# A change to a kernel

A Trainium2 kernel in raw Bass. Each change is traced through the code before it is run; then its result is given, and at the end why.

## The inputs

From the reference program:

~~~python
kernel_name = 'mk_audio_tower_d2_tok_audfeat1024_r4_2c8c79'
~~~

The reference program's inputs, by name, type and shape:

~~~text
x: float32 [16, 256, 256]
L0_attn_Wq: float32 [16, 16, 256]
L0_attn_bq: float32 [16, 16]
L0_attn_Wk: float32 [16, 16, 256]
L0_attn_bk: float32 [16, 16]
L0_attn_Wv: float32 [16, 16, 256]
L0_attn_bv: float32 [16, 16]
L0_ffn_gate_w: bfloat16 [32, 256]
L0_ffn_bias: float32 [32]
L0_ffn_W1: bfloat16 [32, 256, 128]
L0_ffn_W3: bfloat16 [32, 256, 128]
L0_ffn_W2: bfloat16 [32, 128, 256]
L0_ffn_sw1: bfloat16 [128, 256]
L0_ffn_sw3: bfloat16 [128, 256]
L0_ffn_sw2: bfloat16 [256, 128]
L1_attn_Qw: float32 [256, 256]
L1_attn_Kw: float32 [256, 256]
L1_attn_Vw: float32 [256, 256]
L1_ffn_router_w: float32 [8, 256]
L1_ffn_w1: float32 [8, 256, 1024]
L1_ffn_w2: float32 [8, 1024, 256]
~~~

## The kernel

This version passes the check below. Parts that the changes do not touch are left out, as marked.

~~~python
from contextlib import ExitStack
import concourse.bass as bass
from concourse import mybir
ALU = mybir.AluOpType
ACT = mybir.ActivationFunctionType
AX = mybir.AxisListType
F32 = mybir.dt.float32
F32R = mybir.dt.float32r
BF16 = mybir.dt.bfloat16
U32 = mybir.dt.uint32
I32 = mybir.dt.int32
P = 128
TILES = 16
D = 256
KD = D // P
TOKENS = TILES * P
HEADS, HEAD = 16, 16
GROUPS = 4
E0, K0, CAP0, I0 = 32, 4, 256, 128
# ... lines 20 to 28 left out
        self.nc, self.made, self.half = nc, {}, ""
# ... lines 30 to 36 left out
        self.made, self.half = {}, "_2"
# ... lines 38 to 41 left out
        self.par = const % 2
    def lap(self):
        return self.const // 2 if self.loop is None else self.loop + self.const // 2
    def made(self, eng, sem, per=1, n=None):
        eng.wait_ge(sem, self.t * per + (per if n is None else n))
    def before(self, eng, sem, back, per=1, n=None):
        if self.const >= back:
            eng.wait_ge(sem, (self.t - back) * per + (per if n is None else n))
        else:
            assert self.loop is None
# ... lines 52 to 57 left out
    def at(loop, const):
        def tile_at(lag):
            c = const - lag
            if loop is None and not 0 <= c < tiles:
                return None
            return Tile(loop, c)
        return tile_at
# ... lines 65 to 71 left out
def settle(eng, sem):
    eng.sem_inc(sem, 1)
def bc(ap, shape):
    return ap.to_broadcast(shape)
# ... lines 76 to 78 left out
        self.S = Sems(nc)
    def sb(self, name, shape, dt, ctx=None):
        return (ctx or self.ctx).enter_context(self.nc.sbuf_tensor(name, shape, dt))
def allocate(k):
    nc, sb = k.nc, k.sb
    k.psum = k.ctx.enter_context(nc.psum_tensor("psum", [P, 8, 512], F32))
    k.bank = [k.psum[:, i] for i in range(8)]
    k.h = sb("residual", [P, TILES, D], F32)
    k.ident = sb("ident", [P, P], F32)
    k.ident_bf = sb("ident_bf", [P, P], BF16)
    k.causal = sb("causal", [P, P], BF16)
    k.before = sb("before", [P, P], BF16)
    k.ones_bf = sb("ones_bf", [P, P], BF16)
    k.zeros = sb("zeros", [P, D], F32)
    k.nhalf = sb("nhalf", [P, 1], F32)
    k.parity = sb("parity", [P, 2], F32)
# ... lines 95 to 100 left out
    k.stats = sb("stats", [P, 2, 6], F32)
    k.agg = sb("agg", [P, 2, 2], F32)
    k.eps = sb("eps", [P, 2], F32)
    k.mv = sb("mv", [P, TILES, 2], F32)
    k.rstd = sb("rstd", [P, TILES], F32)
# ... lines 106 to 109 left out
    k.gate = sb("gate", [P, KD, E0], F32)
    k.gate_bf = sb("gate_bf", [P, KD, E0], BF16)
    k.bias = sb("bias", [P, E0], F32)
    k.router = sb("router", [P, KD, E1], F32)
    k.count0 = sb("count0", [P, 2, E0], BF16)
    k.count1 = sb("count1", [P, E1], BF16)
    k.first_ctx = ExitStack()
    k.zhi, k.zlo = (sb(n, [P, KD, TOKENS], F32R, k.first_ctx) for n in ("zhi", "zlo"))
    k.table0 = nc.dram_tensor("table0", (E0 * CAP0 + P, 2), U32).ap()
# ... lines 119 to 122 left out
def setup(k):
    nc, S, io = k.nc, k.S, k.io
    n0, n1 = (E0 * CAP0 + P) // P, (E1 * STRIDE1 + P) // P
    with ExitStack() as ctx:
# ... lines 127 to 135 left out
        def _(sp):
            def zeros(rows, sem):
                view = rows.rearrange("(c p) d -> p c d", p=P)
# ... lines 139 to 157 left out
        def _(act):
# ... lines 159 to 167 left out
        def _(pool):
            pool.memset(k.ident[:], 0.0).then_inc(S("filled"), 1)
            pool.memset(k.causal[:], 0.0).then_inc(S("filled"), 1)
            pool.memset(k.ones_bf[:], 1.0).then_inc(S("filled"), 1)
# ... lines 172 to 191 left out
        def _(dve):
# ... lines 193 to 201 left out
            dve.tensor_scalar(init0[:, :, 0], low0[:], float(TOKENS), None, ALU.add).then_inc(S("init_made"), 1)
            dve.tensor_scalar(init1[:, :, 0], low1[:], float(TOKENS), None, ALU.add).then_inc(S("init_made"), 1)
            dve.tensor_scalar(k.parity[:, 0:1], k.parity_i[:, 0:1], -1.0, 1.0, ALU.mult, ALU.add).then_inc(S("init_made"), 1)
            dve.tensor_copy(k.parity[:, 1:2], k.parity_i[:, 1:2]).then_inc(S("init_made"), 1)
# ... lines 206 to 209 left out
def token_attention(k):
    nc, S = k.nc, k.S
    with ExitStack() as ctx:
        sb = lambda n, s, d: k.sb("ta_" + n, s, d, ctx)
        bank = k.bank
        xin, xT = sb("xin", [P, 2, D], F32), sb("xT", [P, 2, KD, P], F32)
        mx, shift = sb("mx", [P, 2], F32), sb("shift", [P, 2], F32)
        probs, total, recip = sb("probs", [P, 2, P], F32), sb("total", [P, 2], F32), sb("recip", [P, 2], F32)
        pT = sb("pT", [P, 2, P], F32)
        scale = D ** -0.5
        block = ctx.enter_context(nc.Block())
        DEPTH, FIRST = 3, 6
        @block.sync
        def _(sp):
            def body(at):
                if t := at(0):
                    t.before(sp, S("ta_xT_turned"), 2)
                    sp.dma_start(xin[:, t.par], k.io["x"][t.t, ::2, :]).then_inc(S(f"ta_xin{t.par}"), 16)
            steps(sp, body, TILES, DEPTH, FIRST)
        @block.tensor
        def _(pe):
            def body(at):
                if t := at(0):
                    pe.wait_ge(S(f"ta_xin{t.par}"), t.lap() * 16 + 16)
                    t.before(pe, S("ta_xT"), 2)
                    for c in range(KD):
                        mm = pe.transpose(bank[t.par][:, c * P:(c + 1) * P], xin[:, t.par, c * P:(c + 1) * P], k.ident[:])
                    mm.then_inc(S("ta_xT_turned"), 1)
                if t := at(1):
                    t.made(pe, S("ta_xT"))
                    t.before(pe, S("ta_probs"), 2)
                    for c in range(KD):
                        mm = pe.matmul(bank[2 + t.par][:, 0:P], xT[:, t.par, c], xT[:, t.par, c], start=c == 0, stop=c == KD - 1)
                    mm.then_inc(S("ta_scores"), 1)
                if t := at(2):
                    t.made(pe, S("ta_probs"))
                    t.before(pe, S("ta_pT"), 2)
                    pe.transpose(bank[4 + t.par][:, 0:P], probs[:, t.par], k.ident[:]).then_inc(S("ta_pT_turned"), 1)
                if t := at(3):
                    t.made(pe, S("ta_pT"))
                    t.before(pe, S("ta_h"), 2)
                    pe.matmul(bank[6 + t.par][:, 0:D], pT[:, t.par], k.h[:, t.t, :], start=True, stop=True).then_inc(S("ta_out"), 1)
            steps(pe, body, TILES, DEPTH, FIRST)
        @block.scalar
        def _(act):
            act.preload_act_table(ACT.Exp)
            def body(at):
                if t := at(0):
                    t.made(act, S("ta_xT_turned"))
                    t.before(act, S("ta_scores"), 2)
                    act.copy(xT[:, t.par].rearrange("p c q -> p (c q)"), bank[t.par][:, 0:D]).then_inc(S("ta_xT"), 1)
                if t := at(1):
                    t.made(act, S("ta_shift"))
                    t.before(act, S("ta_pT_turned"), 2)
                    act.activation(probs[:, t.par], bank[2 + t.par][:, 0:P], ACT.Exp, bias=shift[:, t.par:t.par + 1],
                                   scale=scale, accum_out=total[:, t.par:t.par + 1]).then_inc(S("ta_probs"), 1)
            steps(act, body, TILES, DEPTH, FIRST)
        @block.vector
        def _(dve):
            def body(at):
                if t := at(3):
                    t.made(dve, S("ta_probs"))
                    t.before(dve, S("ta_h"), 2)
                    dve.reciprocal(recip[:, t.par:t.par + 1], total[:, t.par:t.par + 1]).then_inc(S("ta_recip"), 1)
                if t := at(1):
                    t.made(dve, S("ta_scores"))
                    t.before(dve, S("ta_shift"), 2)
                    dve.tensor_reduce(mx[:, t.par:t.par + 1], bank[2 + t.par][:, 0:P], AX.X, ALU.max).then_inc(S("ta_max"), 1)
                if t := at(3):
                    t.made(dve, S("ta_recip"))
                    t.made(dve, S("ta_out"))
                    dve.tensor_scalar(k.h[:, t.t, :], bank[6 + t.par][:, 0:D], recip[:, t.par:t.par + 1], None,
                                      ALU.mult).then_inc(S("ta_h"), 1)
                if t := at(1):
                    t.made(dve, S("ta_max"))
                    t.before(dve, S("ta_probs"), 2)
                    dve.tensor_scalar(shift[:, t.par:t.par + 1], mx[:, t.par:t.par + 1], -scale, None,
                                      ALU.mult).then_inc(S("ta_shift"), 1)
                if t := at(3):
                    t.made(dve, S("ta_h"))
                    settle(dve, S("settled_dve"))
                    dve.bn_stats(k.stats[:, t.par], k.h[:, t.t, :]).then_inc(S("ta_stats"), 1)
# ... lines 292 to 295 left out
                if t := at(3):
                    t.made(dve, S("ta_stats"))
                    settle(dve, S("settled_dve"))
                    dve.bn_aggr(k.agg[:, t.par], k.stats[:, t.par]).then_inc(S("ta_mv"), 1)
                    t.made(dve, S("ta_mv"))
                    dve.tensor_tensor(k.mv[:, t.t, :], k.agg[:, t.par], k.eps[:], ALU.add).then_inc(S("ta_ve"), 1)
            steps(dve, body, TILES, DEPTH, FIRST)
        @block.gpsimd
        def _(pool):
            with pool.Fori(0, TILES) as t:
                pool.wait_ge(S("ta_ve"), t + 1)
                pool.tensor_tensor(k.rstd[:, bass.ds(t, 1)], k.mv[:, t, 1:2], k.nhalf[:], ALU.pow)
def head_attention(k):
    nc, S = k.nc, k.S
    with ExitStack() as ctx:
        sb = lambda n, s, d: k.sb("ha_" + n, s, d, ctx)
        bank = k.bank
        z, zT = sb("z", [P, 2, D], F32), sb("zT", [P, 2, KD, P], F32)
        q = [sb(f"q{o}", [P, 2, 2, P], F32) for o in range(2)]
# ... lines 315 to 321 stand in the diff
        z2, z2T = sb("z2", [P, 2, D], F32), sb("z2T", [P, 2, KD, P], F32)
        eg, s1 = sb("eg", [P, 2, E0], F32), sb("s1", [P, 2, E0], F32)
        gate, biased = sb("gate", [P, 2, E0], F32), sb("biased", [P, 2, E0], F32)
        top, topi = sb("top", [P, 2, 8], F32), sb("topi", [P, 2, 8], U32)
        choice = sb("choice", [P, 2, K0], F32)
        onehot, picked = sb("onehot", [P, 2, K0, E0], F32), sb("picked", [P, 2, K0, E0], F32)
        ranked = sb("ranked", [P, 2, K0, E0], F32)
        chosen = sb("chosen", [P, 2, E0], BF16)
        w, wsum, wr = sb("w", [P, 2, K0], F32), sb("wsum", [P, 2, 2], F32), sb("wr", [P, 2, 1], F32)
        rank, kept = sb("rank", [P, 2, K0], F32), sb("kept", [P, 2, K0], F32)
        slot, slot2 = sb("slot", [P, 2, K0], F32), sb("slot2", [P, 2, K0], F32)
# ... lines 333 to 339 stand in the diff
        @block.tensor
        def _(pe):
# ... lines 342 to 350 stand in the diff
                rows = slice(32 * g, 32 * g + 32)
                for n in range(4):
                    mm = pe.matmul(b[:, n * P:(n + 1) * P], q[n % 2][rows, t.par, n // 2], kT[rows, t.par, n // 2],
                                   start=n == 0, stop=False, skip_group_check=True)
                mm = pe.matmul(b[:].rearrange("p (n q) -> p n q", n=4), k.ident_bf[:], bc(k.causal[:].unsqueeze(1), [P, 4, P]),
                               start=False, stop=True, skip_group_check=True)
                mm.then_inc(S("ha_scores"), 1)
            def turn_probs(t, g):
                t.made(pe, S("ha_probs"), 4, g + 1)
# ... lines 360 to 363 left out
                for n in range(4):
                    c = (4 * g + n) * P
                    mm = pe.transpose(bank[B_PT + g % 2][:, n * P:(n + 1) * P], probs[:, t.par, c:c + P], k.ident[:])
                mm.then_inc(S("ha_pT_turned"), 1)
            def weigh(t, g):
                t.made(pe, S("ha_pT"), 4, g + 1)
                if g == 0:
                    t.made(pe, S("ha_v"))
                    t.before(pe, S("ha_o"), 1)
                for n in range(4):
                    head = 8 * (n // 2) + 2 * g + n % 2
                    mm = pe.matmul(bank[B_O][:, head * (HEAD + 1):(head + 1) * (HEAD + 1)], pT[:, g, n * P:(n + 1) * P],
# ... lines 376 to 382 stand in the diff
                    turn_probs(p, 0)
# ... lines 384 to 390 stand in the diff
                if s:
# ... lines 392 to 412 stand in the diff
                                           start=d == 0, stop=d == KD - 1)
                    mm.then_inc(S("ha_q_projected"), 1)
                if s:
                    scores(s, 2)
                if p:
                    turn_probs(p, 2)
                    weigh(p, 1)
                if f:
                    f.before(pe, S("ha_v"), 1)
                    for c in range(2):
                        for d in range(KD):
                            pe.matmul(bank[B_KV][:, c * P:(c + 1) * P], wk[:, d, c * P:(c + 1) * P], zT[:, f.par, d],
                                      start=d == 0, stop=d == KD - 1)
# ... lines 426 to 452 stand in the diff
            act.preload_act_table(ACT.Exp)
            def copy_probs(t, g):
                t.made(act, S("ha_pT_turned"), 4, g + 1)
# ... lines 456 to 484 stand in the diff
                    exponentials(s, 2)
                if f:
                    f.made(act, S("ha_kv_projected"))
                    f.before(act, S("ha_scores"), 2, 4)
# ... lines 489 to 506 stand in the diff
            for par in range(2):
                dve.memset(v[:, par, :, HEAD:HEAD + 1], 1.0)
                for c in range(2):
# ... lines 510 to 527 stand in the diff
                dve.tensor_scalar(s1[:, r.par], eg[:, r.par], 1.0, None, ALU.add).then_inc(S("r0_s1"), 1)
                yield
                r.made(dve, S("r0_s1"))
                dve.reciprocal(gate[:, r.par], s1[:, r.par]).then_inc(S("r0_gate"), 1)
                yield
                r.made(dve, S("r0_gate"))
                dve.tensor_tensor(biased[:, r.par], gate[:, r.par], k.bias[:], ALU.add).then_inc(S("r0_biased"), 1)
                yield
                r.made(dve, S("r0_biased"))
                settle(dve, S("settled_dve"))
                dve.max(top[:, r.par], biased[:, r.par]).then_inc(S("r0_top"), 1)
                yield
                r.made(dve, S("r0_top"))
                settle(dve, S("settled_dve"))
                dve.max_index(topi[:, r.par], top[:, r.par], biased[:, r.par]).then_inc(S("r0_topi"), 1)
                yield
                r.made(dve, S("r0_topi"))
                dve.tensor_copy(choice[:, r.par], topi[:, r.par, 0:K0]).then_inc(S("r0_choice"), 1)
                yield
                r.made(dve, S("r0_choice"))
                dve.tensor_tensor(onehot[:, r.par], bc(k.iota_e[:].unsqueeze(1), [P, K0, E0]),
                                  bc(choice[:, r.par].unsqueeze(2), [P, K0, E0]), ALU.is_equal).then_inc(S("r0_onehot"), 1)
                yield
                r.made(dve, S("r0_onehot"))
                with nc.allow_low_precision("counts of 0 and 1"):
                    dve.tensor_reduce(chosen[:, r.par], onehot[:, r.par].rearrange("p n e -> p e n"), AX.X,
                                      ALU.add).then_inc(S("r0_chosen"), 1)
                yield
            def weights(w_):
                par = w_.par
                w_.made(dve, S("r0_ranks"))
                dve.tensor_tensor(ranked[:, par], onehot[:, par],
                                  bc(bank[B_Q][:, 2 * E0 + D:3 * E0 + D].unsqueeze(1), [P, K0, E0]), ALU.mult
                                  ).then_inc(S("r0_ranked"), 1)
                dve.tensor_tensor(picked[:, par], onehot[:, par], bc(gate[:, par].unsqueeze(1), [P, K0, E0]), ALU.mult
                                  ).then_inc(S("r0_picked"), 1)
                dve.tensor_tensor(k.count0[:, 1 - par], k.count0[:, par], chosen[:, par], ALU.add).then_inc(S("r0_counted"), 1)
                yield
                w_.made(dve, S("r0_ranked"))
                dve.tensor_reduce(rank[:, par], ranked[:, par], AX.X, ALU.add).then_inc(S("r0_rank"), 1)
                w_.made(dve, S("r0_picked"))
                dve.tensor_reduce(w[:, par], picked[:, par], AX.X, ALU.add).then_inc(S("r0_w"), 1)
                yield
                w_.made(dve, S("r0_rank"))
                dve.tensor_scalar(kept[:, par], rank[:, par], float(CAP0), None, ALU.is_lt).then_inc(S("r0_kept"), 1)
                dve.scalar_tensor_tensor(slot[:, par], choice[:, par], float(CAP0), rank[:, par], ALU.mult, ALU.add
                                         ).then_inc(S("r0_slot"), 1)
                w_.made(dve, S("r0_w"))
                dve.tensor_reduce(wsum[:, par, 0:1], w[:, par], AX.X, ALU.add).then_inc(S("r0_wsum"), 1)
                yield
                w_.made(dve, S("r0_slot"))
                w_.made(dve, S("r0_kept"))
                dve.scalar_tensor_tensor(slot2[:, par], slot[:, par], k.trash0[:, 0:1], kept[:, par], ALU.subtract,
                                         ALU.mult).then_inc(S("r0_slot2"), 1)
                w_.made(dve, S("r0_wsum"))
                dve.tensor_scalar(wsum[:, par, 1:2], wsum[:, par, 0:1], 1e-12, None, ALU.max).then_inc(S("r0_clipped"), 1)
                yield
                w_.made(dve, S("r0_slot2"))
                if w_.const >= 2:
                    dve.wait_ge(S(f"r0_scattered{par}"), w_.lap() * 16 * K0)
                dve.tensor_scalar(to[:, par], slot2[:, par], k.trash0[:, 0:1], None, ALU.add).then_inc(S("r0_to"), 1)
                w_.made(dve, S("r0_clipped"))
                dve.reciprocal(wr[:, par], wsum[:, par, 1:2]).then_inc(S("r0_wr"), 1)
                dve.tensor_copy(pay[:, par, :, 0], bc(k.ids[:, bass.ds(w_.t, 1)], [P, K0])).then_inc(S("r0_pay"), 1)
                yield
                w_.made(dve, S("r0_wr"))
# ... lines 594 to 690 stand in the diff
            for par in range(2):
                sp.wait_ge(S(f"r0_stored{par}"), 16 * TILES // 2)
def first_mixture(k):
    nc, S = k.nc, k.S
    TURN, SC = 4, CAP0 // P
    SG = 512 // P
    with ExitStack() as ctx:
        sb = lambda n, s, d: k.sb("m0_" + n, s, d, ctx)
        bank = k.bank
# ... lines 700 to 710 left out
        xh, xl = sb("xh", [P, 2, KD, CAP0], F32R), sb("xl", [P, 2, KD, CAP0], F32R)
        sg, hf = sb("sg", [P, 2, CAP0], F32), sb("hf", [P, 2, CAP0], F32)
        hh, hl = sb("hh", [P, 2, CAP0], F32R), sb("hl", [P, 2, CAP0], F32R)
# ... lines 714 to 721 left out
        def _(sp):
# ... lines 723 to 727 left out
            def weights(e, u):
                sp.dma_start(raw[:, u], k.io["moe0"][e]).then_inc(S(f"m0_raw{u}"), 16)
# ... lines 730 to 751 left out
        def _(pool):
            pool.wait_ge(S("m0_listed"), 2)
            count = pool.value_load(turns[0:1, 0:1], min_val=1, max_val=E0 // TURN)
            def gather(v, u):
                for c in range(SC):
                    pool.indirect_dma_start(out=x[:, u, c, :], out_offset=None, in_=k.z0,
                                            in_offset=bass.IndirectOffsetOnAxis(ap=slots[:, v, c, 0:1], axis=0)
# ... lines 759 to 785 left out
        def _(pe):
            pe.matmul(bank[B_C][:, 0:E0], k.ones_bf[:], k.count0[:, 0], start=True, stop=True).then_inc(S("m0_counted"), 1)
# ... lines 788 to 841 left out
        def _(act):
# ... lines 843 to 850 left out
            with act.Fori(0, count) as i:
                for pair in range(TURN // 2):
# ... lines 853 to 859 left out
                    for m, u, v in both:
                        act.wait_ge(S("m0_y"), m + 1)
                        act.wait_ge(S(f"m0_slots{v}"), i * 16 + 16)
                        for c in range(SC):
                            act.activation(yw[:, v, c], bank[B_Y + u][:, c * D:(c + 1) * D], ACT.Copy,
                                           scale=slots[:, v, c, 1:2].bitcast(F32)).then_inc(S("m0_y_weighted"), 1)
        @block.vector
        def _(dve):
# ... lines 868 to 929 left out
def last_attention(k):
    nc, S = k.nc, k.S
    with ExitStack() as ctx:
        sb = lambda n, s, d: k.sb("la_" + n, s, d, ctx)
        bank = k.bank
# ... lines 935 to 937 left out
        mx, shift = sb("mx", [P, 2], F32), sb("shift", [P, 2], F32)
        probs, total, recip = sb("probs", [P, 2, P], F32), sb("total", [P, 2], F32), sb("recip", [P, 2], F32)
# ... lines 940 to 947 left out
        chosen, both = sb("chosen", [P, 2, E1], BF16), sb("both", [P, E1], BF16)
# ... lines 949 to 951 left out
        to, pay = sb("to", [P, 2, K1], U32), sb("pay", [P, 2, K1, 2], U32)
        B_ZT, B_QK, B_V, B_S, B_PT, B_O, B_Z3T, B_R = range(8)
        LOGITS, RANKS = slice(0, 2 * E1), slice(2 * E1, 4 * E1)
        DEPTH, FIRST = 5, 8
        scale = D ** -0.5
# ... lines 957 to 960 left out
        def _(sp):
            def body(at):
                if a := at(0):
                    a.before(sp, S("la_added"), 2)
                    sp.dma_start(ac[:, a.par], k.acc[bass.ts(a.t, P), :]).then_inc(S(f"la_ac{a.par}"), 16)
                if r := at(4):
                    r.made(sp, S("la_z3"))
                    sp.dma_start(k.z1[bass.ts(r.t, P), :], z3[:, r.par]).then_inc(S(f"la_stored{r.par}"), 16)
                    r.made(sp, S("la_base"))
                    sp.dma_start(k.out[bass.ts(r.t, P), :], base[:, r.par]).then_inc(S(f"la_out{r.par}"), 16)
# ... lines 971 to 975 left out
        def _(pe):
            def body(at):
                f, s, p, r, w_ = (at(n) for n in range(1, 6))
# ... lines 979 to 1037 left out
        def _(act):
# ... lines 1039 to 1065 left out
        def _(dve):
            dve.memset(k.count1[:], 0.0).then_inc(S("la_set"), 1)
            dve.wait_ge(S("la_set"), 1)
            def norm(t, tag, stats, agg):
                t.made(dve, S(f"la_{tag}"))
                settle(dve, S("settled_dve"))
                dve.bn_stats(stats[:, t.par], k.h[:, t.t, :]).then_inc(S(f"la_{tag}_stats"), 1)
                yield
                t.made(dve, S(f"la_{tag}_stats"))
                settle(dve, S("settled_dve"))
                dve.bn_aggr(agg[:, t.par], stats[:, t.par]).then_inc(S(f"la_{tag}_mv"), 1)
                yield
                t.made(dve, S(f"la_{tag}_mv"))
                dve.tensor_tensor(k.mv[:, t.t, :], agg[:, t.par], k.eps[:], ALU.add
                                  ).then_inc(S(f"la_{tag}_ve"), 1)
                yield
            def route(rr):
# ... lines 1083 to 1113 left out
            def weights(ww):
# ... lines 1115 to 1148 left out
            def body(at):
                a, f, s, p, r, w_ = (at(n) for n in range(6))
                rr, ww = pair(r), pair(w_)
                small = weights(ww) if ww else iter(())
# ... lines 1153 to 1213 left out
        def _(pool):
            def body(at):
                a, p, r, ww = at(0), at(3), at(4), pair(at(5))
                if r:
                    r.made(pool, S("la_z3"))
                    if r.const >= 2:
                        pool.wait_ge(S(f"la_out{r.par}"), r.lap() * 16)
                    pool.tensor_tensor(base[:, r.par], k.h[:, r.t, :], z3[:, r.par], ALU.add).then_inc(S("la_base"), 1)
                for t, tag, made in ((a, "added", "a"), (p, "h", "h")):
                    if t:
                        t.made(pool, S(f"la_{tag}_ve"))
                        pool.tensor_tensor(k.rstd[:, bass.ds(t.t, 1)], k.mv[:, t.t, 1:2], k.nhalf[:], ALU.pow
                                           ).then_inc(S(f"la_{made}_rstd"), 1)
                if ww:
                    ww.made(pool, S("r1_to"))
                    ww.made(pool, S("r1_pay"), 2)
                    settle(pool, S("settled_pool"))
                    for t in range(2):
                        for n in range(K1):
                            pool.indirect_dma_start(out=k.table1, out_offset=bass.IndirectOffsetOnAxis(ap=to[:, t, n:n + 1], axis=0),
                                                    in_=pay[:, t, n, :], in_offset=None, bounds_check=E1 * STRIDE1 - 1,
                                                    oob_is_err=False).then_inc(S("r1_scattered"), 16)
            steps(pool, body, TILES, DEPTH, FIRST)
            pool.wait_ge(S("r1_scattered"), 16 * K1 * TILES)
def second_mixture(k):
    nc, S = k.nc, k.S
# ... lines 1240 to 1244 left out
    with ExitStack() as ctx:
        sb = lambda n, s, d: k.sb("m1_" + n, s, d, ctx)
        bank = k.bank
# ... lines 1248 to 1260 left out
        DEPTH, FIRST = 1, 2
# ... lines 1262 to 1268 left out
        def _(sp):
            def body(at):
                if x_ := at(0):
                    x_.before(sp, S("m1_w1_lo"), 1)
                    sp.dma_start(raw[0][:], k.io["w1"][x_.t]).then_inc(S("m1_raw1"), 16)
                    if x_.const >= 2:
                        sp.wait_ge(S("m1_added"), (x_.t - 1) * ALL)
                    sp.dma_start(slots[:, x_.par], table_rows[x_.t]).then_inc(S(f"m1_slots{x_.par}"), 16)
                    x_.before(sp, S("m1_w2_lo"), 1)
                    sp.dma_start(raw[1][:], k.io["w2"][x_.t]).then_inc(S("m1_raw2"), 16)
            steps(sp, body, E1, DEPTH, FIRST)
        @block.gpsimd
        def _(pool):
            def body(at):
                x_, c_ = at(0), at(1)
                if x_:
                    pool.wait_ge(S(f"m1_slots{x_.par}"), x_.lap() * 16 + 16)
                    x_.before(pool, S("m1_x_turned"), 2, ROUNDS)
                    settle(pool, S("settled_pool"))
                    for c in range(SC):
                        n = rows(c)
                        pool.indirect_dma_start(out=x[0:n, x_.par, c, :], out_offset=None, in_=k.z1,
                                                in_offset=bass.IndirectOffsetOnAxis(ap=slots[0:n, x_.par, c, 0:1], axis=0)
                                                ).then_inc(S(f"m1_x{x_.par}"), 16)
                if c_:
                    for c in range(SC):
                        n = rows(c)
                        c_.made(pool, S("m1_y_weighted"), SC, c + 1)
                        if c == 0:
                            c_.before(pool, S("m1_added"), 1, ALL)
                        settle(pool, S("settled_pool"))
                        pool.indirect_dma_start(out=k.out, out_offset=bass.IndirectOffsetOnAxis(ap=slots[0:n, c_.par, c, 0:1], axis=0),
                                                in_=yw[0:n, c, :], in_offset=None, compute_op=ALU.add
                                                ).then_inc(S("m1_added"), 16)
# ... lines 1303 to 1351 left out
            def body(at):
                x_, c_ = at(0), at(1)
                if c_:
                    hidden(c_)
                for c in range(SC):
                    if c_:
                        output(c_, c)
                    if x_ and c < ROUNDS:
                        turn(x_, c)
# ... lines 1361 to 1408 left out
            def body(at):
                x_, c_ = at(0), at(1)
                if c_:
                    for f in range(FC1):
                        c_.made(dve, S("m1_hh"), FC1, f + 1)
                        dve.tensor_tensor(hl[:, f], hf[:, f % 2], hh[:, f].bitcast(F32), ALU.subtract
                                          ).then_inc(S("m1_hl"), 1)
                        if f == 1:
                            lower(c_, 2)
                for c in range(SC):
                    if c == 0 and x_:
                        lower(x_, 1)
                    if c_:
                        weigh(c_, c)
                    if x_ and c < ROUNDS:
                        x_.made(dve, S("m1_xh"), ROUNDS, c + 1)
                        (to, held), (part, _) = turned(c, xl, c % 2), turned(c, xh, c % 2)
                        dve.tensor_tensor(to, held, part.bitcast(F32), ALU.subtract).then_inc(S("m1_xl"), 1)
# ... lines 1427 to 1472 left out
~~~

## The check

Each version is built for the chip and then run in the instruction-level simulator with its race detector on. The run must end, and the outputs must be finite and agree with the reference within bounds. A version can fail by a data race, a semaphore race, a deadlock, NaN or inf, wrong values, a read of memory that it has not written, or a refusal by the build. The simulator fills memory that was never written with NaN and refuses most reads of bytes that still belong to an earlier tile.

## Change 1, to the kernel above

~~~diff
--- before.py
+++ after.py
@@ -315,7 +315,7 @@
         kT = sb("kT", [P, 2, 2, P], F32)
         v = sb("v", [P, 2, HEADS, HEAD + 1], F32)
         bqm = sb("bqm", [P, 2, 2], F32)
-        mx = sb("mx", [P, 2, HEADS], F32)
+        mx, shift = sb("mx", [P, 2, HEADS], F32), sb("shift", [P, 2, HEADS], F32)
         probs = sb("probs", [P, 2, HEADS * P], F32)
         pT = sb("pT", [P, GROUPS, 4 * P], F32)
         recip, o = sb("recip", [P, 2, HEADS, 1], F32), sb("o", [P, 2, D], F32)
@@ -333,7 +333,7 @@
         to = sb("to", [P, 2, K0], U32)
         pay = sb("pay", [P, 2, K0, 2], U32)
         B_ZT, B_Q, B_S, B_PT, B_O, B_KV = 0, 1, 2, 4, 6, 7
-        DEPTH, FIRST = 4, 6
+        DEPTH, FIRST = 5, 8
         scale = HEAD ** -0.5
         wq, wk, wv = (k.wqkv[:, n] for n in range(3))
         block = ctx.enter_context(nc.Block())
@@ -342,9 +342,9 @@
             def scores(t, g):
                 b = bank[B_S + g % 2]
                 if g >= 2:
-                    t.made(pe, S("ha_centred"), 4, g - 1)
+                    t.made(pe, S("ha_probs"), 4, g - 1)
                 else:
-                    t.before(pe, S("ha_centred"), 1, 4, g + 3)
+                    t.before(pe, S("ha_probs"), 1, 4, g + 3)
                 if g == 0:
                     t.made(pe, S("ha_q"), 2)
                     t.made(pe, S("ha_k"), 2)
@@ -376,7 +376,7 @@
                                    v[:, t.par, head], start=True, stop=True)
                 mm.then_inc(S("ha_out"), 1)
             def body(at):
-                f, s, p, r, w_ = (at(n) for n in range(5))
+                e, f, s, p, r, c_ = (at(n) for n in range(6))
                 if s:
                     scores(s, 0)
                 if p:
@@ -384,7 +384,8 @@
                 if f:
                     f.made(pe, S("ha_z"))
                     f.before(pe, S("ha_zT"), 1)
-                    f.before(pe, S("r0_hi"), 4)
+                    if c_:
+                        c_.made(pe, S("r0_hi"))
                     for c in range(KD):
                         mm = pe.transpose(bank[B_ZT][:, c * P:(c + 1) * P], z[:, f.par, c * P:(c + 1) * P], k.ident[:])
                     mm.then_inc(S("ha_zT_turned"), 1)
@@ -392,21 +393,11 @@
                     scores(s, 1)
                 if p:
                     turn_probs(p, 1)
-                if r:
-                    r.made(pe, S("r0_z2"))
-                    r.before(pe, S("r0_hi"), 1)
-                    if f:
-                        f.made(pe, S("ha_zT"))
-                    for c in range(KD):
-                        mm = pe.transpose(bank[B_ZT][:, c * P:(c + 1) * P], z2[:, r.par, c * P:(c + 1) * P], k.ident[:])
-                    mm.then_inc(S("r0_z2T_turned"), 1)
-                if p:
                     weigh(p, 0)
                 if f:
                     f.made(pe, S("ha_zT"))
-                    f.before(pe, S("ha_q"), 1, 2)
-                    if w_:
-                        w_.made(pe, S("r0_ranked"))
+                    if c_:
+                        c_.made(pe, S("r0_eg"))
                     for c in range(2):
                         for d in range(KD):
                             mm = pe.matmul(bank[B_Q][:, c * P:(c + 1) * P], wq[:, d, c * P:(c + 1) * P], zT[:, f.par, d],
@@ -426,27 +417,37 @@
                     for d in range(KD):
                         mm = pe.matmul(bank[B_KV][:, D:2 * D], zT[:, f.par, d], wv[:, d], start=d == 0, stop=d == KD - 1)
                     mm.then_inc(S("ha_kv_projected"), 1)
-                if r:
-                    r.made(pe, S("r0_z2T"))
-                    if w_:
-                        w_.made(pe, S("r0_ranked"))
+                if c_:
+                    c_.made(pe, S("r0_chosen"))
+                    c_.before(pe, S("r0_counted"), 1)
                     if f:
                         f.made(pe, S("ha_q"), 2)
-                    for d in range(KD):
-                        mm = pe.matmul(bank[B_Q][:, D:D + E0], z2T[:, r.par, d], k.gate[:, d], start=d == 0, stop=d == KD - 1)
-                    mm.then_inc(S("r0_logits"), 1)
+                    pe.matmul(bank[B_Q][:, 2 * E0 + D:3 * E0 + D], k.before[:], chosen[:, c_.par], start=True, stop=False)
+                    pe.matmul(bank[B_Q][:, 2 * E0 + D:3 * E0 + D], k.ones_bf[:], k.count0[:, c_.par],
+                              start=False, stop=True).then_inc(S("r0_ranks"), 1)
                 if s:
                     scores(s, 3)
                 if p:
                     turn_probs(p, 3)
                     weigh(p, 2)
+                if r:
+                    r.made(pe, S("r0_z2"))
+                    if f:
+                        f.made(pe, S("ha_zT"))
+                    for c in range(KD):
+                        mm = pe.transpose(bank[B_ZT][:, c * P:(c + 1) * P], z2[:, r.par, c * P:(c + 1) * P], k.ident[:])
+                    mm.then_inc(S("r0_z2T_turned"), 1)
+                if p:
                     weigh(p, 3)
                 if r:
-                    r.made(pe, S("r0_chosen"))
-                    r.before(pe, S("r0_counted"), 1)
-                    pe.matmul(bank[B_Q][:, 2 * E0 + D:3 * E0 + D], k.before[:], chosen[:, r.par], start=True, stop=False)
-                    pe.matmul(bank[B_Q][:, 2 * E0 + D:3 * E0 + D], k.ones_bf[:], k.count0[:, r.par],
-                              start=False, stop=True).then_inc(S("r0_ranks"), 1)
+                    r.made(pe, S("r0_z2T"))
+                    if f:
+                        f.made(pe, S("ha_q"), 2)
+                    if c_:
+                        c_.made(pe, S("r0_ranked"))
+                    for d in range(KD):
+                        mm = pe.matmul(bank[B_Q][:, D:D + E0], z2T[:, r.par, d], k.gate[:, d], start=d == 0, stop=d == KD - 1)
+                    mm.then_inc(S("r0_logits"), 1)
             steps(pe, body, TILES, DEPTH, FIRST)
         @block.scalar
         def _(act):
@@ -456,29 +457,27 @@
                 t.before(act, S("ha_out"), 1, 4, g + 1)
                 act.copy(pT[:, g], bank[B_PT + g % 2][:]).then_inc(S("ha_pT"), 1)
             def exponentials(t, g):
-                c = slice(4 * g * P, 4 * (g + 1) * P)
-                t.made(act, S("ha_centred"), 4, g + 1)
-                act.activation(probs[:, t.par, c], probs[:, t.par, c], ACT.Exp, scale=scale).then_inc(S("ha_probs"), 1)
-            def body(at):
-                f, s, p, r = (at(n) for n in range(4))
+                t.made(act, S("ha_shift"), 4, g + 1)
+                t.before(act, S("ha_pT_turned"), 2, 4, g + 1)
+                for n in range(4):
+                    c = 4 * g + n
+                    e_ = act.activation(probs[:, t.par, c * P:(c + 1) * P], bank[B_S + g % 2][:, n * P:(n + 1) * P], ACT.Exp,
+                                        bias=shift[:, t.par, c:c + 1], scale=scale)
+                e_.then_inc(S("ha_probs"), 1)
+            def body(at):
+                e, f, s, p, r, c_ = (at(n) for n in range(6))
                 if p:
                     copy_probs(p, 0)
-                if s:
-                    exponentials(s, 0)
                 if f:
                     f.made(act, S("ha_zT_turned"))
                     f.before(act, S("ha_kv_projected"), 2)
                     act.copy(zT[:, f.par].rearrange("p c q -> p (c q)"), bank[B_ZT][:, 0:D]).then_inc(S("ha_zT"), 1)
+                if s:
+                    exponentials(s, 0)
                 if p:
                     copy_probs(p, 1)
                 if s:
                     exponentials(s, 1)
-                if r:
-                    r.made(act, S("r0_z2T_turned"))
-                    r.before(act, S("r0_lo"), 2)
-                    act.copy(z2T[:, r.par].rearrange("p c q -> p (c q)"), bank[B_ZT][:, 0:D]).then_inc(S("r0_z2T"), 1)
-                    act.copy(k.zhi[:, :, bass.ts(r.t, P)], bank[B_ZT][:, 0:D].rearrange("p (c q) -> p c q", c=KD)
-                             ).then_inc(S("r0_hi"), 1)
                 if p:
                     copy_probs(p, 2)
                 if s:
@@ -489,18 +488,24 @@
                     for c in range(2):
                         act.activation(kT[:, f.par, c], bank[B_KV][:, c * P:(c + 1) * P], ACT.Identity,
                                        bias=k.bqk[:, 1, c:c + 1]).then_inc(S("ha_k"), 1)
-                if r:
-                    r.made(act, S("r0_logits"))
-                    r.before(act, S("r0_s1"), 2)
-                    act.activation(eg[:, r.par], bank[B_Q][:, D:D + E0], ACT.Exp, scale=-1.0).then_inc(S("r0_eg"), 1)
                 if p:
                     copy_probs(p, 3)
+                if r:
+                    r.made(act, S("r0_z2T_turned"))
+                    r.before(act, S("r0_lo"), 2)
+                    act.copy(z2T[:, r.par].rearrange("p c q -> p (c q)"), bank[B_ZT][:, 0:D]).then_inc(S("r0_z2T"), 1)
+                    act.copy(k.zhi[:, :, bass.ts(r.t, P)], bank[B_ZT][:, 0:D].rearrange("p (c q) -> p c q", c=KD)
+                             ).then_inc(S("r0_hi"), 1)
                 if s:
                     exponentials(s, 3)
                 if f:
                     f.before(act, S("ha_out"), 2, 4)
                     act.copy(v[:, f.par, :, 0:HEAD], bank[B_KV][:, D:2 * D].rearrange("p (h e) -> p h e", h=HEADS)
                              ).then_inc(S("ha_v"), 1)
+                if r:
+                    r.made(act, S("r0_logits"))
+                    r.before(act, S("r0_s1"), 2)
+                    act.activation(eg[:, r.par], bank[B_Q][:, D:D + E0], ACT.Exp, scale=-1.0).then_inc(S("r0_eg"), 1)
             steps(act, body, TILES, DEPTH, FIRST)
         @block.vector
         def _(dve):
@@ -510,18 +515,16 @@
                     dve.tensor_scalar(bqm[:, par, c:c + 1], k.bqk[:, 0, c:c + 1], k.parity[:, par:par + 1], None, ALU.mult)
             dve.memset(k.count0[:, 0], 0.0).then_inc(S("ha_set"), 1)
             dve.wait_ge(S("ha_set"), 1)
-            def centre(t, g):
-                c = 4 * g
-                view = bank[B_S + g % 2][:].rearrange("p (n q) -> p n q", n=4)
+            def shifts(t, g):
+                c = slice(4 * g, 4 * g + 4)
                 t.made(dve, S("ha_scores"), 4, g + 1)
-                t.before(dve, S("ha_centred"), 2, 4, g + 1)
-                dve.tensor_reduce(mx[:, t.par, c:c + 4], view, AX.X, ALU.max).then_inc(S("ha_max"), 1)
+                t.before(dve, S("ha_shift"), 2, 4, g + 1)
+                dve.tensor_reduce(mx[:, t.par, c], bank[B_S + g % 2][:].rearrange("p (n q) -> p n q", n=4), AX.X, ALU.max
+                                  ).then_inc(S("ha_max"), 1)
                 yield
                 t.made(dve, S("ha_max"), 4, g + 1)
-                t.before(dve, S("ha_pT_turned"), 2, 4, g + 1)
-                dve.tensor_tensor(probs[:, t.par, c * P:(c + 4) * P].rearrange("p (n q) -> p n q", n=4), view,
-                                  bc(mx[:, t.par, c:c + 4].unsqueeze(2), [P, 4, P]), ALU.subtract
-                                  ).then_inc(S("ha_centred"), 1)
+                t.before(dve, S("ha_probs"), 2, 4, g + 1)
+                dve.tensor_scalar(shift[:, t.par, c], mx[:, t.par, c], -scale, None, ALU.mult).then_inc(S("ha_shift"), 1)
                 yield
             def route(r):
                 r.made(dve, S("r0_eg"))
@@ -594,97 +597,113 @@
                 dve.scalar_tensor_tensor(pay[:, par, :, 1].bitcast(F32), w[:, par], wr[:, par], kept[:, par], ALU.mult,
                                          ALU.mult).then_inc(S("r0_pay"), 1)
                 yield
-            def body(at):
-                f, s, p, r, w_ = (at(n) for n in range(5))
-                small = iter(())
+            def norm(p):
+                par = p.par
+                view = bank[B_O][:, 0:HEADS * (HEAD + 1)].rearrange("p (h e) -> p h e", h=HEADS)
+                p.made(dve, S("ha_out"), 4)
+                dve.reciprocal(recip[:, par], view[:, :, HEAD:HEAD + 1]).then_inc(S("ha_recip"), 1)
+                yield
+                p.made(dve, S("ha_recip"))
+                dve.tensor_tensor(o[:, par].rearrange("p (h e) -> p h e", h=HEADS), view[:, :, 0:HEAD],
+                                  bc(recip[:, par], [P, HEADS, HEAD]), ALU.mult).then_inc(S("ha_o"), 1)
+                yield
+                p.made(dve, S("ha_o"))
+                p.made(dve, S("ha_bv"))
+                dve.tensor_tensor(k.h[:, p.t, :], k.h[:, p.t, :], o[:, par], ALU.add).then_inc(S("ha_h"), 1)
+                yield
+                p.made(dve, S("ha_h"))
+                settle(dve, S("settled_dve"))
+                dve.bn_stats(k.stats[:, par], k.h[:, p.t, :]).then_inc(S("ha_stats"), 1)
+                yield
+                p.made(dve, S("ha_stats"))
+                settle(dve, S("settled_dve"))
+                dve.bn_aggr(k.agg[:, par], k.stats[:, par]).then_inc(S("ha_mv"), 1)
+                yield
+                p.made(dve, S("ha_mv"))
+                dve.tensor_tensor(k.mv[:, p.t, :], k.agg[:, par], k.eps[:], ALU.add).then_inc(S("ha_ve"), 1)
+                yield
+            def body(at):
+                e, f, s, p, r, c_ = (at(n) for n in range(6))
+                norming = norm(r) if r else iter(())
+                routing = route(c_) if c_ else iter(())
+                weighing = weights(c_) if c_ else iter(())
+                shifting = [shifts(s, g) if s else iter(()) for g in range(4)]
+                next(norming, None)
+                if e:
+                    e.before(dve, S("ha_zT_turned"), 2)
+                    dve.tensor_scalar(z[:, e.par], k.h[:, e.t, :], k.mv[:, e.t, 0:1], k.rstd[:, bass.ds(e.t, 1)],
+                                      ALU.subtract, ALU.mult).then_inc(S("ha_z"), 1)
+                next(norming, None)
+                next(routing, None)
+                next(shifting[0], None)
+                next(norming, None)
+                next(shifting[0], None)
+                next(routing, None)
+                next(norming, None)
+                next(routing, None)
+                next(norming, None)
+                next(routing, None)
+                next(norming, None)
+                next(shifting[1], None)
+                next(routing, None)
+                next(shifting[1], None)
                 if f:
-                    f.before(dve, S("ha_zT_turned"), 2)
-                    dve.tensor_scalar(z[:, f.par], k.h[:, f.t, :], k.mv[:, f.t, 0:1], k.rstd[:, bass.ds(f.t, 1)],
-                                      ALU.subtract, ALU.mult).then_inc(S("ha_z"), 1)
+                    f.made(dve, S("ha_q_projected"))
+                    f.before(dve, S("ha_scores"), 2, 4)
+                    for o_ in range(2):
+                        dve.scalar_tensor_tensor(q[o_][:, f.par], bank[B_Q][:, 0:D].rearrange("p (c q) -> p c q", c=2),
+                                                 k.parity[:, o_:o_ + 1],
+                                                 bc(bqm[:, o_].unsqueeze(2), [P, 2, P]), ALU.mult, ALU.add
+                                                 ).then_inc(S("ha_q"), 1)
+                        next(routing, None)
                 if r:
                     r.made(dve, S("ha_rstd"))
                     if r.const >= 2:
                         dve.wait_ge(S(f"r0_stored{r.par}"), r.lap() * 16)
                     dve.tensor_scalar(z2[:, r.par], k.h[:, r.t, :], k.mv[:, r.t, 0:1], k.rstd[:, bass.ds(r.t, 1)],
                                       ALU.subtract, ALU.mult).then_inc(S("r0_z2"), 1)
-                if w_:
-                    small = weights(w_)
-                for g in range(4):
-                    if s:
-                        for _ in centre(s, g):
-                            next(small, None)
-                            next(small, None)
-                    elif g < 2:
-                        for _ in range(4):
-                            next(small, None)
-                    if g == 1:
-                        for _ in small:
-                            pass
-                        if f:
-                            f.made(dve, S("ha_q_projected"))
-                            f.before(dve, S("ha_scores"), 2, 4)
-                            for o_ in range(2):
-                                dve.scalar_tensor_tensor(q[o_][:, f.par], bank[B_Q][:, 0:D].rearrange("p (c q) -> p c q", c=2),
-                                                         k.parity[:, o_:o_ + 1],
-                                                         bc(bqm[:, o_].unsqueeze(2), [P, 2, P]), ALU.mult, ALU.add
-                                                         ).then_inc(S("ha_q"), 1)
-                        if r:
-                            r.made(dve, S("r0_hi"))
-                            dve.tensor_tensor(k.zlo[:, :, bass.ts(r.t, P)], z2T[:, r.par],
-                                              k.zhi[:, :, bass.ts(r.t, P)].bitcast(F32), ALU.subtract
-                                              ).then_inc(S("r0_lo"), 1)
-                    if g == 2 and r:
-                        small = route(r)
-                for _ in small:
+                for _ in routing:
                     pass
-                if p:
-                    norm(p)
-            def norm(p):
-                par = p.par
-                view = bank[B_O][:, 0:HEADS * (HEAD + 1)].rearrange("p (h e) -> p h e", h=HEADS)
-                p.made(dve, S("ha_out"), 4)
-                dve.reciprocal(recip[:, par], view[:, :, HEAD:HEAD + 1]).then_inc(S("ha_recip"), 1)
-                p.made(dve, S("ha_recip"))
-                dve.tensor_tensor(o[:, par].rearrange("p (h e) -> p h e", h=HEADS), view[:, :, 0:HEAD],
-                                  bc(recip[:, par], [P, HEADS, HEAD]), ALU.mult).then_inc(S("ha_o"), 1)
-                p.made(dve, S("ha_o"))
-                p.made(dve, S("ha_bv"))
-                dve.tensor_tensor(k.h[:, p.t, :], k.h[:, p.t, :], o[:, par], ALU.add).then_inc(S("ha_h"), 1)
-                p.made(dve, S("ha_h"))
-                settle(dve, S("settled_dve"))
-                dve.bn_stats(k.stats[:, par], k.h[:, p.t, :]).then_inc(S("ha_stats"), 1)
-                p.made(dve, S("ha_stats"))
-                settle(dve, S("settled_dve"))
-                dve.bn_aggr(k.agg[:, par], k.stats[:, par]).then_inc(S("ha_mv"), 1)
-                p.made(dve, S("ha_mv"))
-                dve.tensor_tensor(k.mv[:, p.t, :], k.agg[:, par], k.eps[:], ALU.add).then_inc(S("ha_ve"), 1)
+                for _ in shifting[2]:
+                    pass
+                next(weighing, None)
+                next(weighing, None)
+                for _ in shifting[3]:
+                    next(weighing, None)
+                for _ in weighing:
+                    pass
+                if r:
+                    r.made(dve, S("r0_hi"))
+                    dve.tensor_tensor(k.zlo[:, :, bass.ts(r.t, P)], z2T[:, r.par],
+                                      k.zhi[:, :, bass.ts(r.t, P)].bitcast(F32), ALU.subtract
+                                      ).then_inc(S("r0_lo"), 1)
             steps(dve, body, TILES, DEPTH, FIRST)
         @block.gpsimd
         def _(pool):
             def body(at):
-                f, p, w_ = at(0), at(2), at(4)
+                f, r, c_ = at(1), at(4), at(5)
                 if f:
                     f.made(pool, S("ha_z"))
                     pool.tensor_tensor(k.h[:, f.t, :], k.h[:, f.t, :], k.bv[:], ALU.add).then_inc(S("ha_bv"), 1)
-                if w_:
-                    w_.made(pool, S("r0_to"))
-                    w_.made(pool, S("r0_pay"), 2)
+                if r:
+                    r.made(pool, S("ha_ve"))
+                    pool.tensor_tensor(k.rstd[:, bass.ds(r.t, 1)], k.mv[:, r.t, 1:2], k.nhalf[:], ALU.pow
+                                       ).then_inc(S("ha_rstd"), 1)
+                if c_:
+                    c_.made(pool, S("r0_to"))
+                    c_.made(pool, S("r0_pay"), 2)
                     settle(pool, S("settled_pool"))
                     for n in range(K0):
-                        pool.indirect_dma_start(out=k.table0, out_offset=bass.IndirectOffsetOnAxis(ap=to[:, w_.par, n:n + 1], axis=0),
-                                                in_=pay[:, w_.par, n, :], in_offset=None, bounds_check=E0 * CAP0 - 1,
-                                                oob_is_err=False).then_inc(S(f"r0_scattered{w_.par}"), 16)
-                if p:
-                    p.made(pool, S("ha_ve"))
-                    pool.tensor_tensor(k.rstd[:, bass.ds(p.t, 1)], k.mv[:, p.t, 1:2], k.nhalf[:], ALU.pow
-                                       ).then_inc(S("ha_rstd"), 1)
+                        pool.indirect_dma_start(out=k.table0, out_offset=bass.IndirectOffsetOnAxis(ap=to[:, c_.par, n:n + 1], axis=0),
+                                                in_=pay[:, c_.par, n, :], in_offset=None, bounds_check=E0 * CAP0 - 1,
+                                                oob_is_err=False).then_inc(S(f"r0_scattered{c_.par}"), 16)
             steps(pool, body, TILES, DEPTH, FIRST)
             for par in range(2):
                 pool.wait_ge(S(f"r0_scattered{par}"), 16 * K0 * TILES // 2)
         @block.sync
         def _(sp):
             def body(at):
-                if r := at(3):
+                if r := at(4):
                     r.made(sp, S("r0_z2"))
                     sp.dma_start(k.z0[bass.ts(r.t, P), :], z2[:, r.par]).then_inc(S(f"r0_stored{r.par}"), 16)
             steps(sp, body, TILES, DEPTH, FIRST)
~~~

### Trace

Step 1. Hunks in order.
- Allocation: adds `shift`, [P, 2, 16] F32, 128 bytes a partition.
- `DEPTH, FIRST` go from 4, 6 to 5, 8.
- PE `scores`: `ha_centred` waits become `ha_probs` waits (banks 2, 3).
- PE body: six stages, e=0, f=1, s=2, p=3, r=4, c_=5. The z2 transposes (bank 0), logits and ranks (bank 1) move. The waits `f.before(ha_q,1,2)`, `r.before(r0_hi,1)`, `f.before(r0_hi,4)` and some on `r0_ranked` go.
- ACT: Exp reads B_S directly with bias `shift`, in four instructions; the z2T/hi copies and eg move later.
- DVE: `centre` becomes `shifts`; `norm` becomes a generator for r; routing and weighing both serve c_; z is made for e; lo moves last.
- Pool: f at 1, rstd at 4, scatter at 5, rstd before scatter. SP: z0 store at 4.

Step 2. Can the unrolling constants break `before`? Inside the loop the smallest const is 8-5=3, and the largest `back` left is 2, so `assert self.loop is None` is not reached. The loop covers tiles 8 to 15, an even number, so par is stable. `lap()` for const 3 gives loop+1, matching t=2*loop+3. The body of `steps` is left out; `last_attention` uses the same 5, 8.

Step 3. Score banks. Group g=2 reuses bank 2 of g=0 and waits `t.made(pe, S("ha_probs"), 4, g - 1)`, count 4t+1, which is the Exp of group 0. For g=0 of tile t the wait is 4(t-1)+3, the Exp of group 2; for g=1 it is 4(t-1)+4, group 3. Is the DVE max read of the bank also over? Exp waited on `ha_shift`, which followed `ha_max`. The increment sits on the last of four Exps, and the Trainium skill says ScalarE is strict FIFO. DVE and ACT never read one score bank together for the same reason.

Step 4. `shift` and `mx`. Writer of shift[:, par, 4g:4g+4]: the DVE `tensor_scalar`, after `ha_max` at 4t+g+1. Reader: Exp after `ha_shift` at 4t+g+1. Rewriting at t+2 waits for `ha_probs` at 4t+g+1, and rewriting mx waits for `ha_shift` at the same count. Increments come in group order 0..3 on each engine. `bias=shift[:, t.par, c:c + 1]` is [P,1] in SBUF, legal. Values: exp(scale*x - scale*max) equals exp(scale*(x - max)).

Step 5. probs. Exp writes probs[s.par] once `ha_pT_turned` shows tile s-2 group g read. The earlier code kept that wait on DVE; ACT holds it now. PE turns wait `ha_probs`, so every element is written first.

Step 6. Bank 1, the riskiest. Take trip 9: f=8, s=7, p=6, r=5, c_=4.
- q projection of 8 overwrites what DVE read for q of 7: `scores(s, 0)` already waited `t.made(pe, S("ha_q"), 2)` for 7. That covers the dropped wait.
- ACT's eg read of 4: `c_.made(pe, S("r0_eg"))` closes it.
- DVE's ranked read of tile 3: PE waited for it in trip 8 before the logits, by `c_.made(pe, S("r0_ranked"))`.
- Ranks of 4 wait `ha_q` of 8, `r0_chosen` of 4 and `r0_counted` of 3.
- Logits of 5 wait `ha_q` of 8 and `r0_ranked` of 4. ACT's eg of 5 comes after those.
At trip 17 f is absent: q of 15 is done since scores(15,0) waits for it, and `r0_chosen` of 12 implies eg of 12. Trip 20 has only c_=15. The accumulation groups in the bank never stand open together, so each start flag harms none.

Step 7. Bank 0. With f present, `c_.made(pe, S("r0_hi"))` protects the hi and z2T reads of r-1, and the z2 transposes wait `f.made(pe, S("ha_zT"))`. In trips 17 to 19 f is missing and `r.before(r0_hi,1)` is gone. Does anything order z2 of 13 after hi of 12? PE first waits `r0_chosen` of 12; DVE issued chosen in trip 17 after `r.made(dve, S("r0_hi"))` of 12 in trip 16. The order holds through DVE. At trip 4 no earlier z2 exists.

Step 8. Other banks. Bank 6: `norm` is now one trip late, so weigh(p,0) must wait for r: `t.before(pe, S("ha_o"), 1)` is that wait, and DVE issues ha_o near the top of the trip. Bank 7: kv waits `ha_v` of f-1; the k reads precede v on ACT.

Step 9. Deadlock, trip 9, all engines. DVE: recip(5) needs out(5), done in trip 8. z(9) needs zT_turned(7), done. o(5), s1(4) need trip 8 work. shift(7,0) needs scores(7,0), PE's first. h, stats, aggr, ve of 5 need `ha_bv` of 5, made by Pool in trip 6. shift(7,1) needs scores(7,1); PE before it needs z(8) and hi(4), both from trip 8. q(8) needs the projection: PE needs pT(6,0), ACT's first copy, ha_o(5) and zT(8). z2(5) needs rstd(5), and Pool needs only ve(5). chosen(4) follows. shift(7,2) needs Exp(7,0), available. weigh(6,1) needs ACT's copy 1, after Exp(7,0). Ranks(4) need kv(8) issued, with v(7) old. DVE ranked(4), then shift(7,3), whose scores wait Exp(7,1). No cycle so far.

Step 10. The tail of the trip. ACT: Exp(7,2), k(8), copy 3 after PE turn 3, z2T(5) after PE weigh(6,2) and z2(5), hi, Exp(7,3), v(8) after out of 6 group 3, which needs only copy 3, then eg(5) after logits(5), which needs z2T and ranked(4). DVE lo(5) needs hi(5). Everything waited for stands earlier, so the trip ends.

Step 11. Generator counts. `norm` has six yields and six `next(norming, None)` calls. `route` has eight; five nexts and two in the q loop leave chosen, drained before weighing. For trips 18 on, s is None, and `for _ in weighing` drains the rest.

Step 12. SBUF reuse across stages. z[e.par] is rewritten after zT_turned(e-2). z2[r.par] waits for the store of r-2, and the PE read of r-2 is past since DVE waited hi(r-2). z2T waits `r0_lo` 2 back; its PE read for r-2 ended before eg of r-2. v of f waits out of p, the tile sharing its parity. `eg` waits `r0_s1` 2 back. count0: tile c_ writes 1-par after `r0_ranks`, PE having read par; the last tile, 15, leaves the sum in count0[:, 0], which `first_mixture` reads.

Step 13. Pool and SP. h of f gains bv after `ha_z` of f; DVE adds o three trips later behind `ha_bv`. `to` and `pay` reuse waits `r0_scattered{par}` at lap*64, with no later scatter of that parity issued. Stores count 16 per lap, with 8 laps at the end. The waits are met by one set of increments each.

Step 14. Weighing. No fault was found. The riskiest access is the q projection into bank 1 after its own `ha_q` and `r0_ranked` waits were dropped; the `ha_q` wait in `scores(s, 0)` and the `c_.made(pe, S("r0_ranked"))` before the logits close it. Remaining doubt lies in left-out lines such as `steps` and 360 to 363. The forecast is a pass.

Verdict before the run: it passes the check (chance of passing: 88 in 100).

### Result

The version passed the check.

## Why change 1 passed

A near version deadlocked:

~~~text
DeadlockException: Deadlock detected!
simulate(): machine quiescent with 33 timeline(s) still parked — deadlock:
  core 0 I-1798: parked on SemWait { wait: SyncWait { sync_type: semaphore, id: 142, ant_name: Some("ha_out"), wait_mode: sem_ge_imm, wait_value: Some(4), wait_reg: None }, receive_overhead_ns: 8 }
  core 0 I-2369: parked on SemWait { wait: SyncWait { sync_type: semaphore, id: 142, ant_name: Some("ha_out"), wait_mode: sem_ge_imm, wait_value: Some(4), wait_reg: None }, receive_overhead_ns: 7 }
[cut]
~~~

From that version to this one:

~~~diff
--- before.py
+++ after.py
@@ -489,7 +489,4 @@
                         act.activation(kT[:, f.par, c], bank[B_KV][:, c * P:(c + 1) * P], ACT.Identity,
                                        bias=k.bqk[:, 1, c:c + 1]).then_inc(S("ha_k"), 1)
-                    f.before(act, S("ha_out"), 2, 4)
-                    act.copy(v[:, f.par, :, 0:HEAD], bank[B_KV][:, D:2 * D].rearrange("p (h e) -> p h e", h=HEADS)
-                             ).then_inc(S("ha_v"), 1)
                 if p:
                     copy_probs(p, 3)
@@ -502,4 +499,8 @@
                 if s:
                     exponentials(s, 3)
+                if f:
+                    f.before(act, S("ha_out"), 2, 4)
+                    act.copy(v[:, f.par, :, 0:HEAD], bank[B_KV][:, D:2 * D].rearrange("p (h e) -> p h e", h=HEADS)
+                             ).then_inc(S("ha_v"), 1)
                 if r:
                     r.made(act, S("r0_logits"))
~~~

The change crowds more waits onto the ACT queue, and the easiest break is the copy into `v`. It waits `f.before(act, S("ha_out"), 2, 4)`. With f at lag 1 and p at lag 3, the tile two back is p itself. Its fourth `ha_out` comes from `weigh(p, 3)`, which waits for the fourth `ha_pT`, made by ACT's own `copy_probs(p, 3)`. The version is right because that copy stands before the wait in ACT's order.

The near version placed the `v` copy before `copy_probs(p, 3)`. At f=2, p=0 the wait is (2-2)*4+4 = 4, the printed `wait_value: Some(4)` on `ha_out`. Only three groups of tile 0 can be weighed, so the count stops at 3. ACT waits for PE and PE for ACT. The second parked wait for 4 is likely DVE's `p.made(dve, S("ha_out"), 4)` in `norm` for tile 0; the message names no engine.

Here PE also has the z2 transposes ahead of `weigh(p, 3)`. They need `r0_z2`, which DVE makes without any ACT work placed after the `v` copy, so the trip still ends. The rule comes from the code: on an in-order queue, a wait must not need something issued later on that queue.

The trace in hindsight. The forecast was right. Step 10 decided it: it placed copy 3 before v(8) on ACT and found that the `v` wait could be met, the point the near version broke. Its words "which needs only copy 3" are false. On PE, `weigh(p, 3)` also stands behind `r.made(pe, S("r0_z2"))` and the z2 transposes, so it needs z2(5) as well; step 10 had z2(5) available, so the conclusion holds. Step 2's "The loop covers tiles 8 to 15" rests on the left-out `steps`. The pass settles the doubts about `steps` and the other left-out lines for this check only; no chip run is shown.

To carry over. When a software-pipelined stage is reordered on an engine, trace each lagged wait to the tile it names, and check that nothing needed for that increment stands later on the same engine's queue.
